# A change to a kernel

A Trainium2 kernel in Tile for eight cores. Each change is traced through the code before it is run; then its result is given, and at the end why.

## The inputs

From the reference program:

~~~python
kernel_name = 'mk_seq_preln_d1_jaxref_r4_e4cb5b'
~~~

The reference program's inputs, by name, type and shape, before any split over the cores:

~~~text
L0_attn_x: bfloat16 [8, 1024, 256]
L0_attn_ln1_g: bfloat16 [256]
L0_attn_ln1_b: bfloat16 [256]
L0_attn_ln2_g: bfloat16 [256]
L0_attn_ln2_b: bfloat16 [256]
L0_attn_Wr: bfloat16 [256, 256]
L0_attn_Ww: bfloat16 [256, 256]
L0_attn_Wk: bfloat16 [256, 256]
L0_attn_Wv: bfloat16 [256, 256]
L0_attn_Wo: bfloat16 [256, 256]
L0_attn_time_decay: bfloat16 [256]
L0_attn_time_first: bfloat16 [256]
L0_attn_Wkey: bfloat16 [1024, 256]
L0_attn_Wval: bfloat16 [256, 1024]
L0_attn_Wrec: bfloat16 [256, 256]
L0_ffn_expert_sel: bfloat16 [32, 256]
L0_ffn_keys: bfloat16 [32, 256, 128]
L0_ffn_values: bfloat16 [32, 128, 256]
~~~

## The kernel

This version passes the check below.

~~~python
import math
from contextlib import ExitStack
import concourse.bass as bass
import concourse.tile as tile
from concourse import mybir
from concourse.masks import make_identity
AF = mybir.ActivationFunctionType
ALU = mybir.AluOpType
BF = mybir.dt.bfloat16
F32 = mybir.dt.float32
S, D, F, NE, P = 1024, 256, 1024, 32, 128
EPS = 1e-5
LN_SCALE = 2.0 ** -37
TMAX = 256
TILES = [1, 2, 2, 2, 1]
STARTS = [0, 1, 3, 5, 7]
NCH = len(TILES)
LEAD = 2
NWARM = 160
ORDER = (
)
CHOICE = (
    ""
)
def input_shard_spec():
    return {"L0_attn_x": (("core_a", "core_b", "hbm"), None, None)}
def kernel(tc, ins, outs):
    nc = tc.nc
    out = outs[0]
    x = ins["L0_attn_x"]
    PSUM = bass.MemoryType.PSUM
    with ExitStack() as es:
        def pool(name, bufs, **kw):
            return es.enter_context(tc.tile_pool(name=name, bufs=bufs, **kw))
        const = pool("const", 1)
        work = pool("work", 1)
        small = pool("small", 6)
        scp = pool("scp", 4)
        krp = pool("krp", 2)
        gbp = pool("gbp", 8)
        dram = pool("dram", 1, space=bass.MemoryType.DRAM)
        psAs = [pool(f"psA{i}", n, space=PSUM) for i, n in enumerate((2, 2, 1))]
        psS = pool("psS", 2, space=PSUM)
        psO = pool("psO", 1, space=PSUM)
        nc.scalar.preload_act_table_set("natural_log_exp_and_others")
        ident = const.tile([P, P], BF, name="ident")
        make_identity(nc, ident[:])
        xt = [const.tile([P, TILES[c], D], BF, name=f"x{c}") for c in range(NCH)]
        def loadx(eng, c):
            eng.dma_start(out=xt[c][:], in_=x[0, STARTS[c] * P:(STARTS[c] + TILES[c]) * P, :].rearrange("(n p) d -> p n d", p=P))
        NV = 5
        colb = const.tile([P, NV, 2], BF, name="colb")
        colf = const.tile([P, NV, 2], F32, name="colf")
        def loadcol(eng, i, key):
            eng.dma_start(out=colb[:, i, :], in_=ins[key][:].rearrange("(h p) -> p h", p=P))
        def cvt(i, n):
            return nc.gpsimd.tensor_copy(colf[:, i:i + n, :], colb[:, i:i + n, :])
        g1, b1, tdec, g2, b2 = (colf[:, i, :] for i in range(NV))
        def loadT(name, key, rows, cols):
            t = const.tile([P, cols // P, rows], BF, name=name)
            nc.sync.dma_start_transpose(out=t[:], in_=ins[key][:, :])
            return t
        loadx(nc.sync, 0)
        for i, key in enumerate(("ln1_g", "ln1_b", "time_decay", "ln2_g", "ln2_b")):
            loadcol(nc.scalar if i < 3 else nc.sync, i, f"L0_attn_{key}")
        WwT = loadT("WwT", "L0_attn_Ww", D, D)
        WkT = loadT("WkT", "L0_attn_Wk", D, D)
        WvT = loadT("WvT", "L0_attn_Wv", D, D)
        loadx(nc.sync, 1)
        WrT = loadT("WrT", "L0_attn_Wr", D, D)
        WoT = loadT("WoT", "L0_attn_Wo", D, D)
        WkeyT = loadT("WkeyT", "L0_attn_Wkey", F, D)
        WrecT = loadT("WrecT", "L0_attn_Wrec", D, D)
        loadx(nc.sync, 2)
        WvalT = loadT("WvalT", "L0_attn_Wval", D, F)
        selT = loadT("selT", "L0_ffn_expert_sel", NE, D)
        loadx(nc.sync, 3)
        loadx(nc.sync, 4)
        keys = const.tile([P, 2, NE, P], BF, name="keys")
        vals = const.tile([P, NE, D], BF, name="vals")
        for q in range(4):
            e0 = q * 8
            for h in range(2):
                nc.sync.dma_start(out=keys[:, h, e0:e0 + 8, :],
                                  in_=ins["L0_ffn_keys"][e0:e0 + 8, h * P:(h + 1) * P, :].rearrange("e p f -> p e f"))
            nc.sync.dma_start(out=vals[:, e0:e0 + 8, :],
                              in_=ins["L0_ffn_values"][e0:e0 + 8].rearrange("e f v -> f e v"))
        def cst(name, v):
            t = const.tile([P, 1], F32, name=name)
            nc.vector.memset(t[:], v)
            return t
        c_eps = cst("c_eps", EPS)
        c_eps2 = cst("c_eps2", EPS * EPS)
        c_den = cst("c_den", 1e-8 * LN_SCALE)
        c_lns = cst("c_lns", math.log(LN_SCALE))
        c_one = cst("c_one", 1.0)
        dbc = const.tile([P, 2, TMAX], F32, name="dbc")
        decay = const.tile([P, 2], F32, name="decay")
        nc.gpsimd.memset(dbc[:], 1.0)
        def stats(src, tag, out):
            n = src.shape[1]
            mv = small.tile([P, n, 2], F32, name=f"mv{tag}")
            out.append(mv)
            sts = [small.tile([P, 6], F32, name=f"st{tag}{i}") for i in range(n)]
            for i in range(n):
                yield nc.vector.bn_stats(sts[i][:], src[:, i, :])
            for i in range(n):
                yield nc.vector.bn_aggr(mv[:, i, :], sts[i][:])
        def rstd(mv, bias, scale, tag, out):
            r = small.tile([P, mv.shape[1]], F32, name=f"r{tag}")
            out.append(r)
            yield nc.scalar.activation(r[:], mv[:, :, 1], AF.Ln, bias=bias[:], scale=scale)
            yield nc.scalar.activation(r[:], r[:], AF.Exp, scale=-0.5)
        def normalize(dst, src, mv, r):
            for i in range(src.shape[1]):
                yield nc.vector.tensor_scalar(dst[:, i, :], src[:, i, :], mv[:, i, 0:1], r[:, i:i + 1],
                                              op0=ALU.subtract, op1=ALU.mult)
        last = {}
        engines = {"V": nc.vector, "P": nc.gpsimd, "A": nc.scalar}
        choice = dict(w.split("=") for w in CHOICE.split())
        def pick(key, default):
            return engines[choice.get(key, default)]
        def affine(eng, dst, src, scale, bias):
            if eng is nc.scalar:
                return eng.activation(dst, src, AF.Identity, bias=bias, scale=scale)
            return eng.tensor_scalar(dst, src, scale, bias, op0=ALU.mult, op1=ALU.add)
        def copy(eng, dst, src):
            return eng.copy(dst, src) if eng is nc.scalar else eng.tensor_copy(dst, src)
        out1s, gbs, yTs = {}, {}, {}
        def transpose_to(psA, key, dst, src, g=None, b=None):
            n = src.shape[1]
            ps = psA.tile([P, 2, n * P], BF, name="pa")
            for h in range(2):
                for i in range(n):
                    t = nc.tensor.transpose(ps[:, h, i * P:(i + 1) * P], src[:, i, h * P:(h + 1) * P], ident[:])
                yield t
            if g is None:
                yield copy(pick(key, "A"), dst[:], ps[:]), key
            else:
                for h in range(2):
                    k = f"{key}{h}"
                    yield affine(pick(k, "A"), dst[:, h, :], ps[:, h, :], g[:, h:h + 1], b[:, h:h + 1]), k
        def attn(c):
            NT = TILES[c]
            T = NT * P
            psA = psAs[c % 3]
            z = str(c % 3)
            xc = xt[c]
            res = []
            def wt(name, dt, shape=(P, 2, T)):
                return work.tile(list(shape), dt, name=name + z)
            yield from stats(xc, "1", res)
            mv = res[-1]
            yield from rstd(mv, c_eps2, 1.0 + EPS, "r1", res)
            r1 = res[-1]
            xn = wt("xn", BF, (P, NT, D))
            yield from normalize(xn, xc, mv, r1)
            xnT = wt("xnT", BF)
            if c == 0:
                yield cvt(0, 3)
            yield from transpose_to(psA, f"tx{c}", xnT, xn, g1, b1)
            if c == 0:
                yield nc.scalar.activation(decay[:], tdec, AF.Exp)
                for h in range(2):
                    yield pick(f"db{h}", "P").tensor_scalar(dbc[:, h, :], dbc[:, h, :], decay[:, h:h + 1], None, op0=ALU.mult), f"db{h}"
                yield cvt(3, 2)
            def proj(W):
                ps = psA.tile([P, 2, T], F32, name="pa")
                for h in range(2):
                    for k in range(2):
                        t = nc.tensor.matmul(ps[:, h, :], lhsT=W[:, k, h * P:(h + 1) * P], rhs=xnT[:, k, :],
                                             start=(k == 0), stop=(k == 1))
                return ps, t
            ew = wt("ew", F32)
            psw, t = proj(WwT)
            yield t
            yield nc.scalar.activation(ew[:], psw[:], AF.Exp)
            psk, t = proj(WkT)
            yield t
            yield nc.vector.tensor_tensor(ew[:], psk[:], ew[:], op=ALU.subtract)
            yield nc.scalar.activation(ew[:], ew[:], AF.Exp)
            ek = ew
            den = wt("den", F32)
            num = wt("num", F32)
            last[c] = [(den[:, h, T - 1:T], num[:, h, T - 1:T]) for h in range(2)]
            for h in range(2):
                yield nc.vector.tensor_tensor_scan(den[:, h, :], dbc[:, h, :T], ek[:, h, :], last[c - 1][h][0] if c else 0.0,
                                                   op0=ALU.mult, op1=ALU.add)
            psv, t = proj(WvT)
            yield t
            ev = wt("ev", F32)
            yield nc.vector.tensor_tensor(ev[:], psv[:], ek[:], op=ALU.mult)
            psr, t = proj(WrT)
            yield t
            er = wt("er", F32)
            yield nc.scalar.activation(er[:], psr[:], AF.Exp, scale=-1.0)
            yield pick(f"mn{c}", "V").tensor_scalar(er[:], er[:], 2.0 ** 60, None, op0=ALU.min), f"mn{c}"
            yield nc.scalar.activation(er[:], er[:], AF.Ln, bias=c_one[:])
            ld = wt("ld", F32)
            yield nc.scalar.activation(ld[:], den[:], AF.Ln, bias=c_den[:], scale=LN_SCALE)
            for h in range(2):
                yield nc.vector.tensor_tensor_scan(num[:, h, :], dbc[:, h, :T], ev[:, h, :], last[c - 1][h][1] if c else 0.0,
                                                   op0=ALU.mult, op1=ALU.add)
            yield pick(f"ad{c}", "V").tensor_tensor(ld[:], ld[:], er[:], op=ALU.add), f"ad{c}"
            yield nc.scalar.activation(ld[:], ld[:], AF.Exp, scale=-1.0, bias=c_lns[:])
            rw = wt("rw", BF)
            yield pick(f"rw{c}", "V").tensor_tensor(rw[:], ld[:], num[:], op=ALU.mult), f"rw{c}"
            yield from rstd(mv, c_eps, 1.0, "r0", res)
            r0 = res[-1]
            nm = small.tile([P, NT], F32, name="nm")
            yield nc.vector.scalar_tensor_tensor(nm[:], mv[:, :, 0], -1.0, r0[:], op0=ALU.mult, op1=ALU.mult)
            hh = wt("hh", F32, (P, NT, D))
            for i in range(NT):
                k = f"hh{c}{i}"
                yield affine(pick(k, "P"), hh[:, i, :], xc[:, i, :], r0[:, i:i + 1], nm[:, i:i + 1]), k
            ps = psA.tile([P, NT, D], F32, name="pa")
            for i in range(NT):
                for k in range(2):
                    t = nc.tensor.matmul(ps[:, i, :], lhsT=rw[:, k, i * P:(i + 1) * P], rhs=WoT[:, k, :],
                                         start=(k == 0), stop=(k == 1))
            yield t
            yield nc.vector.tensor_tensor(hh[:], ps[:], hh[:], op=ALU.add)
            x2 = hh
            yield from stats(x2, "2", res)
            mv2 = res[-1]
            yield from rstd(mv2, c_eps, 1.0, "r2", res)
            r2 = res[-1]
            xn2 = wt("xn", BF, (P, NT, D))
            yield from normalize(xn2, x2, mv2, r2)
            out1 = const.tile([P, NT, D], F32, name=f"out1_{c}")
            yield pick(f"oo{c}", "P").tensor_tensor(out1[:], x2[:], xc[:], op=ALU.add), f"oo{c}"
            x2T = wt("xnT", BF)
            yield from transpose_to(psA, f"ty{c}", x2T, xn2, g2, b2)
            kk = work.tile([P, 8, T], BF, name="kk" + z)
            FG = 512 // T
            for f in range(0, 8, FG):
                ps = psA.tile([P, FG, T], F32, name="pa")
                for j in range(FG):
                    for k in range(2):
                        t = nc.tensor.matmul(ps[:, j, :], lhsT=WkeyT[:, k, (f + j) * P:(f + j + 1) * P], rhs=x2T[:, k, :],
                                             start=(k == 0), stop=(k == 1))
                yield t
                kr = krp.tile([P, FG, T], BF, name="kr" + z)
                yield nc.scalar.activation(kr[:], ps[:], AF.Relu)
                yield pick(f"kk{c}{f}", "V").tensor_tensor(kk[:, f:f + FG, :], kr[:], kr[:], op=ALU.mult), f"kk{c}{f}"
            ps = psA.tile([P, NT, D], F32, name="pa")
            for i in range(NT):
                for k in range(2):
                    t = nc.tensor.matmul(ps[:, i, :], lhsT=x2T[:, k, i * P:(i + 1) * P], rhs=WrecT[:, k, :],
                                         start=(k == 0), stop=(k == 1))
            yield t
            rr = wt("ev", F32, (P, NT, D))
            yield nc.scalar.activation(rr[:], ps[:], AF.Exp, scale=-1.0)
            yield pick(f"mr{c}", "V").tensor_scalar(rr[:], rr[:], 2.0 ** 60, None, op0=ALU.min), f"mr{c}"
            yield nc.scalar.activation(rr[:], rr[:], AF.Ln, bias=c_one[:])
            yield nc.scalar.activation(rr[:], rr[:], AF.Exp, scale=-1.0)
            pv = psA.tile([P, NT, D], F32, name="pa")
            for i in range(NT):
                for k in range(8):
                    t = nc.tensor.matmul(pv[:, i, :], lhsT=kk[:, k, i * P:(i + 1) * P], rhs=WvalT[:, k, :],
                                         start=(k == 0), stop=(k == 7))
                yield t
            yield nc.vector.tensor_tensor(rr[:], pv[:], rr[:], op=ALU.mult)
            yield pick(f"oa{c}", "V").tensor_tensor(out1[:], rr[:], out1[:], op=ALU.add), f"oa{c}"
            yield from stats(out1, "3", res)
            mv3 = res[-1]
            yield from rstd(mv3, c_eps, 1.0, "r3", res)
            r3 = res[-1]
            y = wt("xn", BF, (P, NT, D))
            yield from normalize(y, out1, mv3, r3)
            yT = const.tile([P, 2, T], BF, name=f"yT{c}")
            yield from transpose_to(psA, f"yc{c}", yT, y)
            pl = psA.tile([P, NT, NE], F32, name="pa")
            for i in range(NT):
                for k in range(2):
                    t = nc.tensor.matmul(pl[:, i, :], lhsT=yT[:, k, i * P:(i + 1) * P], rhs=selT[:, k, :],
                                         start=(k == 0), stop=(k == 1))
            yield t
            L = small.tile([P, NT, NE], F32, name="L")
            sg = small.tile([P, NT, NE], F32, name="sg")
            yield nc.scalar.activation(sg[:], pl[:], AF.Exp, scale=-1.0)
            yield nc.vector.tensor_copy(L[:], pl[:])
            m8 = small.tile([P, NT, 8], F32, name="m8")
            gt = small.tile([P, NT, NE], BF, name="gt")
            gb = []
            yield nc.vector.tensor_scalar(sg[:], sg[:], 1.0, None, op0=ALU.add)
            yield nc.vector.reciprocal(sg[:], sg[:])
            for i in range(NT):
                yield nc.vector.max(m8[:, i, :], L[:, i, :])
            for i in range(NT):
                yield nc.vector.scalar_tensor_tensor(gt[:, i, :], L[:, i, :], m8[:, i, 3:4], sg[:, i, :],
                                                     op0=ALU.is_ge, op1=ALU.mult)
            out1s[c], gbs[c], yTs[c] = out1, gb, yT
            if c == 0:
                g = const.tile([P, NE, T], BF, name="gb0")
                for q in range(0, NE, 4):
                    pg = psA.tile([P, 4, T], F32, name="pa")
                    for j in range(4):
                        t = nc.tensor.matmul(pg[:, j, :], lhsT=gt[:, 0, q + j:q + j + 1].to_broadcast([P, P]),
                                             rhs=ident[:], start=True, stop=True)
                    yield t
                    gb.append(g[:, q:q + 4, :])
                    yield copy(pick(f"gc{q}", "A"), g[:, q:q + 4, :], pg[:]), f"gc{q}"
            else:
                pg = psA.tile([NE, T], BF, name="pa")
                for i in range(NT):
                    t = nc.tensor.transpose(pg[:, i * P:(i + 1) * P], gt[:, i, :], ident[:])
                yield t
                gT = small.tile([NE, T], BF, name="gT")
                yield nc.vector.tensor_copy(gT[:], pg[:])
                gd = dram.tile([NE, T], BF, name=f"gd{c}")
                yield nc.sync.dma_start(out=gd[:], in_=gT[:])
                for q in range(4):
                    g = gbp.tile([P, 8, T], BF, name="gb")
                    for j in range(0, 8, 512 // T):
                        gb.append(g[:, j:j + 512 // T, :])
                    yield nc.sync.dma_start(out=g[:], in_=gd[q * 8:(q + 1) * 8, :].partition_broadcast(P))
        def moe(c):
            n = TILES[c]
            W = n * P
            G = 512 // W
            yT, gb, out1 = yTs[c], gbs[c], out1s[c]
            acc = psO.tile([P, n, D], F32, name="acc")
            pend = []
            def keymm(e0):
                ps = psS.tile([P, G, W], F32, name="ps")
                for j in range(G):
                    for k in range(2):
                        t = nc.tensor.matmul(ps[:, j, :], lhsT=keys[:, k, e0 + j, :], rhs=yT[:, k, :],
                                             start=(k == 0), stop=(k == 1))
                yield t
                gsl = gb[e0 // G]
                sc = scp.tile([P, G, W], BF, name="sc")
                if c > 0 and (e0 // G) % 3 != 0:
                    sr = scp.tile([P, G, W], BF, name="sr")
                    yield nc.scalar.activation(sr[:], ps[:], AF.Relu)
                    yield pick(f"sm{c}_{e0}", "V").tensor_tensor(sc[:], sr[:], gsl, op=ALU.mult), f"sm{c}_{e0}"
                else:
                    yield nc.vector.scalar_tensor_tensor(sc[:], ps[:], 0.0, gsl, op0=ALU.max, op1=ALU.mult)
                pend.append((e0, sc))
            def accmm(e0, sc):
                for j in range(G):
                    e = e0 + j
                    for i in range(n):
                        t = nc.tensor.matmul(acc[:, i, :], lhsT=sc[:, j, i * P:(i + 1) * P], rhs=vals[:, e, :],
                                             start=(e == 0 and i == 0), stop=(e == NE - 1), skip_group_check=True)
                return t
            for e0 in range(0, NE, G):
                yield from keymm(e0)
                if len(pend) > LEAD:
                    yield accmm(*pend.pop(0))
            while pend:
                yield accmm(*pend.pop(0))
            o = const.tile([P, n, D], BF, name=f"o{c}")
            yield nc.vector.tensor_tensor(o[:], acc[:], out1[:], op=ALU.add)
            every = const.tile([P, 8, n, D], BF, name=f"every{n}")
            with tc.collective(replica_groups=[list(range(8))], shared_outs=[every[:]], sems=1) as cc:
                (recv,) = cc.sems
                inc = cc.remote_dma_broadcast_einops(every[:], o[:], remote_sem=recv, repeat="R p n d -> S p R n d")
                cc.wait_inc(recv, inc, acquire=[every[:]])
            yield "C"
            r0 = STARTS[c] * P
            for i in range(n):
                for r in range(0, 8, 4):
                    eng = nc.scalar if c == NCH - 1 and r else nc.sync
                    t = eng.dma_start(out=out[r:r + 4, r0 + i * P:r0 + (i + 1) * P, :].rearrange("r p d -> p r d"),
                                      in_=every[:, r:r + 4, i, :])
            yield t
        def warm():
            wps = psO.tile([P, P], F32, name="acc")
            for _ in range(NWARM):
                yield nc.tensor.matmul(wps[:], lhsT=ident[:], rhs=ident[:], start=True, stop=True)
        streams = {}
        def step(z):
            if z not in streams:
                streams[z] = warm() if z == "W" else moe("abcde".index(z)) if z in "abcde" else attn(int(z))
            return next(streams[z], None)
        E = mybir.EngineType
        lastn = ''
        seq = 'W0a1b2c3d4e'
        for z in seq:
            n = 0
            while True:
                t = step(z)
                if t is None:
                    break
                tag = t[1] if isinstance(t, tuple) else "-"; t = t[0] if isinstance(t, tuple) else t; lastn = lastn if t == "C" else t.ins.name; print("OPMAP", z, n, lastn, tag, flush=True)
                n += 1
~~~

## The check

Each version is built for the chip and then run in the instruction-level simulator with its race detector on. The run must end, and the outputs must be finite and agree with the reference within bounds. A version can fail by a data race, a semaphore race, a deadlock, NaN or inf, wrong values, a read of memory that it has not written, or a refusal by the build. The simulator fills memory that was never written with NaN and refuses most reads of bytes that still belong to an earlier tile. Tile gives a tile its slot at its first write; tiles of one tag take their slots in the order in which the code first writes them, while other ready work may be reordered; a deadlock over slots is found when the kernel is built. The race detector takes semaphore waits and drains, with what follows from them, as order. Queue order serves between TensorE's matmuls and transposes, except in the row-tile case below; on another engine it does not order a compute instruction's write after an earlier compute instruction's read, whatever the distance. It also counts as data races, when nothing orders them, two engines on one PSUM bank and 32-partition quadrant, reads included; two matmuls from different row tiles of one tiling mode into one bank and quadrant; and two Pool instructions in which different Q7 cores both read or both write the same 16 partitions, the cores being counted from each operand's start partition. A wait on an engine's compute instruction covers its earlier compute instructions. Most reads of SBUF or PSUM bytes last written under another tensor's name are refused, padding included.

## Change 1, to the kernel above

~~~diff
--- before.py
+++ after.py
@@ -16,6 +16,7 @@
 STARTS = [0, 1, 3, 5, 7]
 NCH = len(TILES)
 LEAD = 2
+CLIP = 41.0
 NWARM = 160
 ORDER = (
 )
@@ -94,6 +95,7 @@
         c_den = cst("c_den", 1e-8 * LN_SCALE)
         c_lns = cst("c_lns", math.log(LN_SCALE))
         c_one = cst("c_one", 1.0)
+        c_clip = cst("c_clip", CLIP)
         dbc = const.tile([P, 2, TMAX], F32, name="dbc")
         decay = const.tile([P, 2], F32, name="decay")
         nc.gpsimd.memset(dbc[:], 1.0)
@@ -111,10 +113,6 @@
             out.append(r)
             yield nc.scalar.activation(r[:], mv[:, :, 1], AF.Ln, bias=bias[:], scale=scale)
             yield nc.scalar.activation(r[:], r[:], AF.Exp, scale=-0.5)
-        def normalize(dst, src, mv, r):
-            for i in range(src.shape[1]):
-                yield nc.vector.tensor_scalar(dst[:, i, :], src[:, i, :], mv[:, i, 0:1], r[:, i:i + 1],
-                                              op0=ALU.subtract, op1=ALU.mult)
         last = {}
         engines = {"V": nc.vector, "P": nc.gpsimd, "A": nc.scalar}
         choice = dict(w.split("=") for w in CHOICE.split())
@@ -124,9 +122,39 @@
             if eng is nc.scalar:
                 return eng.activation(dst, src, AF.Identity, bias=bias, scale=scale)
             return eng.tensor_scalar(dst, src, scale, bias, op0=ALU.mult, op1=ALU.add)
+        def square(key, dst, src):
+            eng = pick(key, "V")
+            if eng is nc.scalar:
+                return eng.activation(dst, src, AF.Square)
+            return eng.tensor_tensor(dst, src, src, op=ALU.mult)
         def copy(eng, dst, src):
             return eng.copy(dst, src) if eng is nc.scalar else eng.tensor_copy(dst, src)
         out1s, gbs, yTs = {}, {}, {}
+        def normalize(key, dst, src, mv, r):
+            n = src.shape[1]
+            ks = [f"{key}{i}" for i in range(n)]
+            nm = small.tile([P, n], F32, name="nm" + key[:2])
+            if all(choice.get(k, "V") == "V" for k in ks):
+                yield "C", "q" + key
+            else:
+                yield negmr(nm, mv, r, "q" + key), "q" + key
+            for i, k in enumerate(ks):
+                eng = pick(k, "V")
+                if eng is nc.vector:
+                    yield eng.tensor_scalar(dst[:, i, :], src[:, i, :], mv[:, i, 0:1], r[:, i:i + 1],
+                                            op0=ALU.subtract, op1=ALU.mult), k
+                else:
+                    yield affine(eng, dst[:, i, :], src[:, i, :], r[:, i:i + 1], nm[:, i:i + 1]), k
+        def negmr(nm, mv, r, key):
+            eng = pick(key, "P")
+            return eng.scalar_tensor_tensor(nm[:], mv[:, :, 0], -1.0, r[:], op0=ALU.mult, op1=ALU.mult)
+        def clipped_exp_neg(key, dst, ps):
+            if choice.get(key, "V") == "A":
+                yield nc.scalar.activation(dst[:], ps[:], AF.Relu, bias=c_clip[:])
+                yield nc.scalar.activation(dst[:], dst[:], AF.Exp, scale=-1.0, bias=c_clip[:]), key
+            else:
+                yield nc.scalar.activation(dst[:], ps[:], AF.Exp, scale=-1.0)
+                yield pick(key, "V").tensor_scalar(dst[:], dst[:], 2.0 ** 60, None, op0=ALU.min), key
         def transpose_to(psA, key, dst, src, g=None, b=None):
             n = src.shape[1]
             ps = psA.tile([P, 2, n * P], BF, name="pa")
@@ -154,7 +182,7 @@
             yield from rstd(mv, c_eps2, 1.0 + EPS, "r1", res)
             r1 = res[-1]
             xn = wt("xn", BF, (P, NT, D))
-            yield from normalize(xn, xc, mv, r1)
+            yield from normalize(f"n1{c}", xn, xc, mv, r1)
             xnT = wt("xnT", BF)
             if c == 0:
                 yield cvt(0, 3)
@@ -193,8 +221,7 @@
             psr, t = proj(WrT)
             yield t
             er = wt("er", F32)
-            yield nc.scalar.activation(er[:], psr[:], AF.Exp, scale=-1.0)
-            yield pick(f"mn{c}", "V").tensor_scalar(er[:], er[:], 2.0 ** 60, None, op0=ALU.min), f"mn{c}"
+            yield from clipped_exp_neg(f"mn{c}", er, psr)
             yield nc.scalar.activation(er[:], er[:], AF.Ln, bias=c_one[:])
             ld = wt("ld", F32)
             yield nc.scalar.activation(ld[:], den[:], AF.Ln, bias=c_den[:], scale=LN_SCALE)
@@ -208,7 +235,7 @@
             yield from rstd(mv, c_eps, 1.0, "r0", res)
             r0 = res[-1]
             nm = small.tile([P, NT], F32, name="nm")
-            yield nc.vector.scalar_tensor_tensor(nm[:], mv[:, :, 0], -1.0, r0[:], op0=ALU.mult, op1=ALU.mult)
+            yield negmr(nm, mv, r0, f"qh{c}"), f"qh{c}"
             hh = wt("hh", F32, (P, NT, D))
             for i in range(NT):
                 k = f"hh{c}{i}"
@@ -226,7 +253,7 @@
             yield from rstd(mv2, c_eps, 1.0, "r2", res)
             r2 = res[-1]
             xn2 = wt("xn", BF, (P, NT, D))
-            yield from normalize(xn2, x2, mv2, r2)
+            yield from normalize(f"n2{c}", xn2, x2, mv2, r2)
             out1 = const.tile([P, NT, D], F32, name=f"out1_{c}")
             yield pick(f"oo{c}", "P").tensor_tensor(out1[:], x2[:], xc[:], op=ALU.add), f"oo{c}"
             x2T = wt("xnT", BF)
@@ -242,7 +269,7 @@
                 yield t
                 kr = krp.tile([P, FG, T], BF, name="kr" + z)
                 yield nc.scalar.activation(kr[:], ps[:], AF.Relu)
-                yield pick(f"kk{c}{f}", "V").tensor_tensor(kk[:, f:f + FG, :], kr[:], kr[:], op=ALU.mult), f"kk{c}{f}"
+                yield square(f"kk{c}{f}", kk[:, f:f + FG, :], kr[:]), f"kk{c}{f}"
             ps = psA.tile([P, NT, D], F32, name="pa")
             for i in range(NT):
                 for k in range(2):
@@ -250,8 +277,7 @@
                                          start=(k == 0), stop=(k == 1))
             yield t
             rr = wt("ev", F32, (P, NT, D))
-            yield nc.scalar.activation(rr[:], ps[:], AF.Exp, scale=-1.0)
-            yield pick(f"mr{c}", "V").tensor_scalar(rr[:], rr[:], 2.0 ** 60, None, op0=ALU.min), f"mr{c}"
+            yield from clipped_exp_neg(f"mr{c}", rr, ps)
             yield nc.scalar.activation(rr[:], rr[:], AF.Ln, bias=c_one[:])
             yield nc.scalar.activation(rr[:], rr[:], AF.Exp, scale=-1.0)
             pv = psA.tile([P, NT, D], F32, name="pa")
@@ -267,7 +293,7 @@
             yield from rstd(mv3, c_eps, 1.0, "r3", res)
             r3 = res[-1]
             y = wt("xn", BF, (P, NT, D))
-            yield from normalize(y, out1, mv3, r3)
+            yield from normalize(f"n3{c}", y, out1, mv3, r3)
             yT = const.tile([P, 2, T], BF, name=f"yT{c}")
             yield from transpose_to(psA, f"yc{c}", yT, y)
             pl = psA.tile([P, NT, NE], F32, name="pa")
@@ -276,19 +302,18 @@
                     t = nc.tensor.matmul(pl[:, i, :], lhsT=yT[:, k, i * P:(i + 1) * P], rhs=selT[:, k, :],
                                          start=(k == 0), stop=(k == 1))
             yield t
-            L = small.tile([P, NT, NE], F32, name="L")
             sg = small.tile([P, NT, NE], F32, name="sg")
             yield nc.scalar.activation(sg[:], pl[:], AF.Exp, scale=-1.0)
-            yield nc.vector.tensor_copy(L[:], pl[:])
             m8 = small.tile([P, NT, 8], F32, name="m8")
             gt = small.tile([P, NT, NE], BF, name="gt")
             gb = []
-            yield nc.vector.tensor_scalar(sg[:], sg[:], 1.0, None, op0=ALU.add)
-            yield nc.vector.reciprocal(sg[:], sg[:])
-            for i in range(NT):
-                yield nc.vector.max(m8[:, i, :], L[:, i, :])
-            for i in range(NT):
-                yield nc.vector.scalar_tensor_tensor(gt[:, i, :], L[:, i, :], m8[:, i, 3:4], sg[:, i, :],
+            yield pick(f"sg{c}", "V").tensor_scalar(sg[:], sg[:], 2.0 ** 60, None, op0=ALU.min), f"sg{c}"
+            for i in range(NT):
+                yield nc.vector.max(m8[:, i, :], pl[:, i, :])
+            yield nc.scalar.activation(sg[:], sg[:], AF.Ln, bias=c_one[:])
+            yield nc.scalar.activation(sg[:], sg[:], AF.Exp, scale=-1.0)
+            for i in range(NT):
+                yield nc.vector.scalar_tensor_tensor(gt[:, i, :], pl[:, i, :], m8[:, i, 3:4], sg[:, i, :],
                                                      op0=ALU.is_ge, op1=ALU.mult)
             out1s[c], gbs[c], yTs[c] = out1, gb, yT
             if c == 0:
@@ -384,5 +409,5 @@
                 t = step(z)
                 if t is None:
                     break
-                tag = t[1] if isinstance(t, tuple) else "-"; t = t[0] if isinstance(t, tuple) else t; lastn = lastn if t == "C" else t.ins.name; print("OPMAP", z, n, lastn, tag, flush=True)
+                tag = t[1] if isinstance(t, tuple) else "-"; t = t[0] if isinstance(t, tuple) else t; lastn = lastn if t is not None and type(t) is str else t.ins.name; print("OPMAP", z, n, lastn, tag, flush=True)
                 n += 1
~~~

### Trace

1. The diff, in order.
- `CLIP = 41.0` and `c_clip = cst("c_clip", CLIP)`: one `[P, 1]` fp32 tile in `const`, written by a Vector memset.
- The old `normalize` goes. New helpers: `square`, `normalize(key, ...)`, `negmr`, `clipped_exp_neg`. `normalize` adds `small` tiles named `nmn1`, `nmn2` and `nmn3`.
- Three call sites of `normalize` get keys `n1{c}`, `n2{c}`, `n3{c}`.
- The `er` and `rr` clips go through `clipped_exp_neg`.
- `nm` for `hh` goes through `negmr`, key `qh{c}`.
- The `kk` square goes through `square`.
- Gate: tile `L` and its copy go. `max` and the gating `scalar_tensor_tensor` read `pl` (PSUM). Add-one plus reciprocal become min, `Ln`, `Exp`.
- The print line accepts any string as `t`.

2. Which branches run? `CHOICE` is `("")`, so `"".split()` is empty and `choice = {}`. Every `pick(key, default)` returns its default, and every `choice.get(key, "V")` returns `"V"`. The Scalar alternatives (`AF.Square`, the biased `Relu`) therefore emit nothing. `c_clip` is written and never read, which costs 4 useful bytes per partition and leaves no read to order.

3. `normalize` with c=0: `key = "n10"`, `ks = ["n100"]`. `all(...)` is true, so it yields `("C", "qn10")` and no `negmr`. With c=1, `ks = ["n110", "n111"]`; c=4 has one key like c=0. The loop then issues the same `tensor_scalar` with `mv[:, i, 0:1]` and `r[:, i:i + 1]`, subtract then multiply, on Vector.
Can the declared `nm` tile, never written here, hurt? A tile takes its slot at the first write, and this one has no write and no read. The only use of that `nm` is in the `affine` arm, guarded by `eng is nc.vector` being false. No NaN source arises there.

4. Does the driver loop survive the new tuples? For `("C", "qn10")`, `tag = t[1]`, `t = "C"`, and `type(t) is str` keeps `lastn`. The plain `yield "C"` in `moe` also goes that way. For `(inst, key)` the loop takes `t.ins.name`. `step` returns None only at exhaustion, and none of the new yields is None provided the builders return an instruction, as they must for the existing `.ins.name`. Closures `small`, `choice`, `pick`, `affine` and `c_one` all exist before `attn` first runs.

5. `clipped_exp_neg` at default: `activation(dst, ps, Exp, scale=-1.0)`, then Vector `tensor_scalar(... 2.0 ** 60, None, op0=ALU.min)`. For `er` and `psr` these are the two removed instructions in the same order with the same operands. For `rr`, `ps` is `[P, NT, D]` and `rr` has that shape, so the same holds. `square` emits `tensor_tensor(dst, src, src, op=ALU.mult)` on Vector into `kk[:, f:f + FG, :]`; this is the removed line. Those three hunks emit no new code.

6. The `qh` hunk does change the machine: `negmr` has `pick(key, "P")`, so `scalar_tensor_tensor(nm[:], mv[:, :, 0], -1.0, r[:], mult, mult)` moves from Vector to GpSimd.
Memory: `mv`, `r0` and `nm` are `small` SBUF tiles, so the ban on GpSimd touching PSUM is not met. Shapes are `[P, NT]` on both inputs and the output; `mv[:, :, 0]` has a step of two fp32.
Order: `mv` comes from Vector `bn_aggr`, `r0` from Scalar `Exp`. Both are tracked tiles, so Tile puts waits on the Pool instruction. The reader is `hh`'s `affine(pick(k, "P"), ...)`, also on Pool, with `nm[:, i:i + 1]` as a pointer scalar. The Trainium skill's GPSIMD page warns that consecutive Pool instructions are not a barrier between Q7 cores. Here every operand starts at partition 0 and spans 128, so core k writes and reads partitions 16k to 16k+15 itself, and Tile also records the read-after-write on `nm`.
Values: `-mean * r0`, as before.

7. Does GpSimd accept the opcode? The kernel already issues Pool `tensor_scalar` with two pointer scalars (`hh`) and Pool `tensor_tensor` (`oo`). `scalar_tensor_tensor` on Pool has no earlier instance in the printed code. The Trainium skill does not say whether it is supported; it names neither a refusal nor a permission. The form is one immediate, two SBUF fp32 inputs and two multiplies, all elementwise. This step remains open as a risk of refusal by the build.

8. Slot pressure of the moved op: `nm` keeps its tag with six slots. Its writer waits only on `mv` and `r0`, and neither depends on any later Pool work. Among the Pool operations before it in the stream, `cvt`, `dbc` and earlier `oo` wait only on earlier values. No cycle forms.

9. Gate, operands. `pl` is `[P, NT, NE]` fp32: 128 or 256 bytes, within one bank. `nc.vector.max(m8[:, i, :], pl[:, i, :])` reads one PSUM input. `scalar_tensor_tensor(gt, pl, m8[:, i, 3:4], sg, ...)` has `pl` in PSUM, `sg` in SBUF and a pointer scalar in SBUF. The Trainium skill's PSUM page allows at most one PSUM tensor input to a VectorE instruction and does not count pointer scalars; that is met. The output `gt` is BF16 in SBUF, so the 4-byte PSUM write rule is not involved.

10. Gate, values. `max` takes the top eight of the fp32 row, and `is_ge` compares the same PSUM words with entry 3, so at least four logits pass, as with the exact fp32 copy `L`. Sigmoid: `sg = min(exp(-l), 2^60)`, then `Ln(sg + 1)`, then `Exp(-.)`, which gives 1/(1+exp(-l)). At l=0: exp is 1, ln 2 is 0.693, the result is 0.5. At a large positive l the result is exp(0)=1. At a large negative l the clip caps the logarithm at 41.6 and the result is about 2^-60, close enough to zero. The output rounds to BF16, whose step exceeds the spline error. `Ln` and `Exp` lie in the preloaded `natural_log_exp_and_others` set, and `c_one` is written by its memset.

11. Gate, ordering. Scalar reads `pl` for `sg`; Vector then reads `pl` twice or more. Could these collide on a bank? Tile serializes two engines in one bank within a tensor, and `pl` has its own bank because PSUM tiles pad to one. `sg` passes Scalar, Vector, Scalar, Scalar, Vector in place, each a tracked dependency.

12. Longer life of `pl`: for c=2, `psAs[2]` has one slot. `pl` is now released after the last gating operation. Between `pl` and the next `pa` tile (`pg`) the code needs only `sg`, `m8` and `gt`, none in `psA`. `pg`'s transpose reads `gt`, whose writer precedes `pl`'s release. For c=0, `pg` is likewise first written after. The chain is acyclic, so a slot deadlock does not follow. Space in `small` falls by the `L` tiles (six slots of up to 256 bytes), outweighing any padding of the tiny new names.

13. Weighing. Numerics, PSUM reads, ordering and slots all close. The riskiest newly placed access is Pool's `nm` write feeding the `hh` reads; it closes by tracked dependencies and identical core partitions. The remaining exposure is the build's acceptance of `scalar_tensor_tensor` on Pool, which no printed line decides against. The forecast is a pass, with a refusal by the build as the leading alternative.

Verdict before the run: it passes the check (chance of passing: 66 in 100).

### Result

The version was refused by the build.

~~~text
ValueError: I-427: Engine Pool is invalid for TensorScalarPtr instruction. Must be DVE. A scalar_tensor_tensor runs only on the Vector engine (DVE), and the compiler refuses the program. Use nc.vector.scalar_tensor_tensor
~~~

## Trying a fix

Step 7 left this risk open. The message's I-427 on engine Pool is the `eng.scalar_tensor_tensor` in `negmr`, where `pick(key, "P")` under key `qh{c}` yields GpSimd. A repair that keeps the product on Pool needs permitted opcodes; every other `scalar_tensor_tensor` names `nc.vector`.

~~~diff
--- before.py
+++ after.py
@@ -148,5 +148,6 @@
         def negmr(nm, mv, r, key):
             eng = pick(key, "P")
-            return eng.scalar_tensor_tensor(nm[:], mv[:, :, 0], -1.0, r[:], op0=ALU.mult, op1=ALU.mult)
+            eng.tensor_tensor(nm[:], mv[:, :, 0], r[:], op=ALU.mult)
+            return eng.tensor_scalar(nm[:], nm[:], -1.0, None, op0=ALU.mult)
         def clipped_exp_neg(key, dst, ps):
             if choice.get(key, "V") == "A":
~~~

Both opcodes already run on Pool in `oo` and `hh`, and negating the rounded product gives the same value. Each core keeps its own partitions and Tile tracks the in-place update of `nm`. The new risk is small: one more Pool instruction per chunk. A fault hidden by the refusal could still show, in the never-written `nmn1` tiles or the gate's PSUM reads, but the trace finds none there. Chance of passing: 85 in 100.

The patched version passed the check.

The run confirms that the build accepts the product and the negation on Pool and that the outputs agree; on a chip the patched version was not run. The patch cures the fault for the check and keeps the move to Pool. It gives up the single instruction: two dependent ones now write `nm`. Naming `nc.vector` in `negmr` would be another mend, at the cost of that move. The `negmr` call inside `normalize` emitted nothing, so no run tested it.

## Why change 1 failed

The deciding rule comes from the build's message: a `scalar_tensor_tensor` has one legal engine, the Vector engine. The kernel before the change met it by naming `nc.vector` outright in the `nm` line, outside the engine choice. The passing run bears this out: the same arithmetic on Pool, as a `tensor_tensor` and a `tensor_scalar`, is accepted.

On a chip. The build refuses this version, so no program exists and nothing reaches a chip.

The trace in hindsight. Step 7 reached the right instruction and left it open, and step 13 then forecast a pass although no line supported acceptance. The evidence in step 7 was Pool `tensor_scalar` and `tensor_tensor`, which say nothing of this opcode. The printed code gave a hint: every earlier `scalar_tensor_tensor` (`nm`, `gt`, `sc`) is written on `nc.vector`, while operations allowed to move go through `pick`. That hint is not proof; the deciding rule is the builder's own.

Step 3 calls the `affine` arm "the only use of that `nm`". The `else` branch above it also writes that tile through `negmr`. Neither runs with an empty `CHOICE`, so the tile stays unwritten and harmless, as the run confirms.

The patched version keeps the gate that reads `pl`, and its pass agrees with the conclusions of steps 9 to 12 under this check.

To carry over. When a change sends an instruction through an engine selector, resolve the default and check that exact opcode on that engine; a `scalar_tensor_tensor` must stay on the Vector engine, even though Pool takes `tensor_scalar` and `tensor_tensor`.
